# A change to a kernel

A Trainium2 kernel in raw Bass. Each change is traced through the code before it is run; then its result is given, and at the end why.

## The inputs

From the reference program:

~~~python
kernel_name = 'mk_flamingo_gated_d1_seqx_r4_9b02d5'
~~~

The reference program's inputs, by name, type and shape:

~~~text
x: float32 [1, 2048, 256]
ctx_1024: float32 [1, 1601, 256]
g_xattn: float32 [1]
g_ffn: float32 [1]
L0_xattn_ln_l_w: float32 [256]
L0_xattn_ln_l_b: float32 [256]
L0_xattn_ln_c_w: float32 [256]
L0_xattn_ln_c_b: float32 [256]
L0_xattn_Wq: float32 [256, 1024]
L0_xattn_Wkv: float32 [256, 2048]
L0_xattn_Wo: float32 [1024, 256]
L0_xattn_bo: float32 [256]
L0_ffn_w_gate: float32 [768, 256]
L0_ffn_w_up: float32 [768, 256]
L0_ffn_w_down: float32 [256, 768]
~~~

## The kernel

This version passes the check below. Parts that the changes do not touch are left out, as marked.

~~~python
from contextlib import ExitStack
import concourse.bass as bass
from concourse import mybir
ALU = mybir.AluOpType
ACT = mybir.ActivationFunctionType
AX_X = mybir.AxisListType.X
F32 = mybir.dt.float32
F32R = mybir.dt.float32r
I16 = mybir.dt.int16
I32 = mybir.dt.int32
U16T = mybir.dt.uint16
P = 128
N, S, DM = 2048, 1601, 256
H, DH = 16, 64
FF = 768
QB = 32
KT = DM // P
PAIRS = H // 2
NB = 512
NBS = N // NB
# ... lines 21 to 28 stand in the diff
WQ0, WT0 = TAIL0, SEGS - NBS
E_BUFS = 4
EPS = 1e-5
# ... lines 32 to 34 left out
QMAX = 32767.0
# ... lines 36 to 38 left out
U16 = 65536.0
FT = FF // P
WBLK = FF // QB
FC = 2 * NB
FCH = FT * N // FC
def rows_of(st):
    return P if st < ST - 1 else SLAST
def cols_of(b):
    return min(NB, S - b * NB)
class Seg:
    def __init__(self, t0, i=None):
        self.t0, self.i = t0, i
    def count(self, per_segment, c):
        v = per_segment * self.t0 + c
        return v if self.i is None else v + per_segment * UNROLL * self.i
    def next(self):
        return Seg(self.t0 + 1, self.i)
def segment_jobs(t):
    if t == 0:
# ... lines 58 to 63 stand in the diff
    wm = t - WT0
    if p < PAIRS:
        jobs.append((6, ("k", p, t % NBS)))
    elif wm < 3:
        jobs += [(6, ("wT", wm, 0)), (7, ("wT", wm, 1))]
    jobs += [(8, ("y", t - 1, 0)), (10, ("y", t - 1, 1))]
# ... lines 70 to 84 left out
def bank_of(key):
    return JOBS[key] % 2
# ... lines 87 to 89 left out
def attention_ffn(nc, x, ctx_rows, g_xattn, g_ffn, ln_l_w, ln_l_b, ln_c_w, ln_c_b,
                  Wq, Wkv, Wo, bo, w_gate, w_up, w_down, out):
    with ExitStack() as ctx:
        def sb(name, shape, dt=F32, stack=ctx):
            return stack.enter_context(nc.sbuf_tensor(name, shape, dt))
        def sem(name):
            return ctx.enter_context(nc.semaphore(name))
        xacc = sb("xacc", [P, NT, DM])
        z = sb("z", [P, NT, DM])
        ident = sb("ident", [P, P])
        ones = sb("ones", [P, P])
        gates = sb("gates", [P, 2])
# ... lines 102 to 121 stand in the diff
            oT = sb("oT", [P, 2, NB], stack=att)
            wst = sb("wst", [P, 2, 3, KT, P], stack=att)
            wo_raw = sb("wo_raw", [P, 2, DM], stack=att)
# ... lines 125 to 137 stand in the diff
                up = sb("up", [P, FT, N], stack=first)
            ui = sb("ui", [P, FT, N], I16, stack=ffn)
            sb("pad2", [P, (2 * KT * N - FT * N // 2)], stack=ffn)
            ohl = sb("ohl", [P, 2, 2, FT, DM], F32R, stack=ffn)
# ... lines 142 to 150 stand in the diff
        ps_s, ps_o, ps_m = ps[:, 0:4, :], ps[:, 4:6, :], ps[:, 6:8, :]
        sc = ps_s.rearrange("p (a h) n -> p a h n", h=2)
# ... lines 153 to 161 stand in the diff
        job_taken = [sem("job_taken0"), sem("job_taken1")]
# ... lines 163 to 170 stand in the diff
        gi_done, sig_done, su_done = sem("gi_done"), sem("sig_done"), sem("su_done")
        gs_done, gq_done, ui_done, ui_pool, o_done = sem("gs_done"), sem("gq_done"), sem("ui_done"), sem("ui_pool"), sem("o_done")
        oi_done, o_high, o_low = sem("oi_done"), sem("o_high"), sem("o_low")
        f2_ready, f2_out, stored = sem("f2_ready"), sem("f2_out"), sem("stored")
        block = ctx.enter_context(nc.Block())
        def await_job(eng, key, seg=None):
            eng.wait_ge(job_ready[bank_of(key)], place_of(key, seg) + 1)
        def await_taken(eng, key, seg=None):
            eng.wait_ge(job_taken[bank_of(key)], place_of(key, seg) + 1)
        def await_all_taken(eng, keys, seg=None):
            for bank in range(2):
                mine = [key for key in keys if bank_of(key) == bank]
                if mine:
                    await_taken(eng, max(mine, key=JOBS.get), seg)
        def segments(eng, run):
            run(Seg(0))
            with eng.Fori(0, LOOPS) as i:
                for t0 in range(LOOP0, LOOP0 + UNROLL):
                    run(Seg(t0, i))
# ... lines 190 to 196 stand in the diff
            return wgu[:, m, part, :, :].rearrange("p k f -> p (k f)")[:, j * NB:(j + 1) * NB]
        def await_ui(eng, e):
            eng.wait_ge((ui_pool, ui_done)[e % 2], e // 2 + 1)
        @block.sync
        def _(sp):
            for b in range(SB - 1):
# ... lines 203 to 243 left out
        def _(pool):
            pool.memset(ident[:, :], 0.0).then_inc(ident_zero, 1)
            pool.wait_ge(ident_zero, 1)
            pool.affine_select(out=ident[:, :], in_=ident[:, :], compare_op=ALU.not_equal, fill=1.0, base=0,
                               pattern=[[-1, P]], channel_multiplier=1).then_inc(ident_done, 1)
            pool.wait_ge(tanh_done, 1)
# ... lines 250 to 255 stand in the diff
                    p = t0 // NBS
                    pool.wait_ge(w_loaded[p % 2], (p // 2 + 1) * 64 if seg.i is None else (p // 2 + 1) * 64 + 64 * seg.i)
                    if t0 > NBS:
                        await_job(pool, ("y", t0 - NBS - 1, 1), seg)
                    pool.tensor_tensor(wo_g[:, p % 2, :], wo_raw[:, p % 2, :], tg[:, 0:1].to_broadcast([P, DM]),
                                       ALU.mult).then_inc(wo_scaled, 1)
                for st in range(1, ST):
                    r = rows_of(st)
                    pool.wait_ge(clip_done, seg.count(ST, st + 1))
                    if st == 1:
                        if t0 >= 2:
                            await_job(pool, ("den", t0 - 2), seg)
                        a = e_buf[:, (ST * t0) % E_BUFS, 1, :]
                    else:
                        pool.wait_ge(sum_b, seg.count(ST - 1, st - 1))
# ... lines 271 to 281 stand in the diff
                        blocks = wpiece[w].rearrange("p (n e) -> p n e", e=QB)
                        by = wsc[:, w, 2 - n, :].unsqueeze(2).to_broadcast([P, WBLK, QB])
                        pool.wait_ge((w_inverse, w_round)[n], w + 1)
                        pool.tensor_tensor(blocks, blocks, by, ALU.mult).then_inc((w_scaled, w_quant)[n], 1)
            segments(pool, run)
            for e in range(FCH):
# ... lines 288 to 295 stand in the diff
        def _(act):
            act.wait_ge(in_small, 16 * 7)
            nc.scalar.activation(tg[:, :], gates[:, :], ACT.Tanh).then_inc(tanh_done, 1)
            def take_T(key, dst, n, w):
                k = key[2]
# ... lines 301 to 317 stand in the diff
                if b < SB - 1:
                    nc.scalar.copy(vb[:, p % 2, 4 * b:4 * b + 4, :],
                                   ps_m[:, bank_of(key), :].rearrange("p (t n) -> p t n", n=P)).then_inc(job_taken[bank_of(key)], 1)
                else:
                    nc.scalar.copy(vb[0:SLAST, p % 2, ST - 1, :], ps_m[0:SLAST, bank_of(key), 0:P]).then_inc(job_taken[bank_of(key)], 1)
            for b in range(SB):
                for k in range(KT):
# ... lines 325 to 331 stand in the diff
                v_take(None, 0, b)
            def w_take(m, j):
                key = ("wT", m, j)
                await_job(act, key)
                nc.scalar.copy(w_at(m, 0, j), ps_m[:, bank_of(key), :]).then_inc(w_high, 1)
            def run(seg):
                t0 = seg.t0
                for st in range(ST):
                    r, g = rows_of(st), ST * t0 + st
                    act.wait_ge(scores_ready, seg.count(ST, st + 1))
                    if g >= E_BUFS:
# ... lines 343 to 345 left out
                        act.wait_ge(sum_a, back.count(ST - 1, s0))
                        act.wait_ge(sum_b, back.count(ST - 1, s0))
                    nc.scalar.activation(e_buf[0:r, g % E_BUFS, :, :], sc[0:r, g % 2, :, :], ACT.Exp,
                                         scale=float(DH) ** -0.5).then_inc(exp_done, 1)
                    p = t0 // NBS + 1
# ... lines 351 to 358 stand in the diff
                        k_take(seg, p, t0 % NBS)
# ... lines 360 to 377 stand in the diff
                f1_take(c)
            for e in range(FCH):
                f1_take(half + 2 * e)
                f1_take(half + 2 * e + 1)
                if e == 0:
                    act.wait_ge(scale_done, 2)
                    act.wait_ge(h_low, KT * NBS)
# ... lines 385 to 398 stand in the diff
                act.wait_ge(oi_done, g + 1)
                if g >= 2:
                    act.wait_ge(f2_ready, g - 1)
                nc.scalar.copy(ohl[:, g % 2, 0, :, :], oi[:, g % 2, :, :]).then_inc(o_high, 1)
        @block.vector
        def _(dve):
            chain = [0]
            def link(ins):
# ... lines 407 to 472 stand in the diff
                link(top(wsc[:, w, 0, :], blocks))
                link(dve.tensor_scalar(wsc[:, w, 1, :], wsc[:, w, 0, :], 1.0 / WMAX, 1e-12, ALU.mult, ALU.max))
                dve.reciprocal(wsc[:, w, 2, :], wsc[:, w, 1, :]).then_inc(w_inverse, 1)
# ... lines 476 to 493 left out
            def invert(seg, t, c):
                bank, w = bank_of(("den", t)), NB // 4
                await_job(dve, ("den", t), seg)
                ins = dve.reciprocal(rden[:, c * w:(c + 1) * w], ps_m[:, bank, c * w:(c + 1) * w])
                if c == 3:
                    ins.then_inc(job_taken[bank], 1)
            def scale_out(seg, t):
                await_taken(dve, ("den", t), seg)
                dve.wait_ge(pv_done, Seg(t, seg.i).count(ST, ST))
                dve.tensor_tensor(oT[:, t % 2, :], ps_o[:, t % 2, :], rden[:, :], ALU.mult).then_inc(norm_done, 1)
            def add_y(seg, t, half):
                key = ("y", t, half)
                n0 = 4 * (t % NBS) + 2 * half
                await_job(dve, key, seg)
                if seg.t0 <= 4:
                    dve.wait_ge(bias_added, NT)
                dst = xacc[:, n0:n0 + 2, :]
                dve.tensor_tensor(dst, ps_m[:, bank_of(key), :].rearrange("p (t d) -> p t d", d=DM), dst,
                                  ALU.add).then_inc(job_taken[bank_of(key)], 1)
            def run(seg):
                t0 = seg.t0
                p = t0 // NBS + 1
                for st in range(ST):
                    r, g = rows_of(st), ST * t0 + st
                    dve.wait_ge(exp_done, seg.count(ST, st + 1))
                    tile = e_buf[0:r, g % E_BUFS, :, :]
                    dve.tensor_scalar(tile, tile, EXP_LO, EXP_HI, ALU.max, ALU.min).then_inc(clip_done, 1)
                    if st >= 2:
# ... lines 522 to 538 stand in the diff
                            w_scales(w + st)
                        if st in (7, 11):
# ... lines 541 to 623 stand in the diff
                    dve.wait_ge(o_high, g - 1)
                    dve.wait_ge(o_low, g - 1)
                dve.tensor_scalar(oi[:, g % 2, :, :], gt[:, :, DM * g:DM * g + DM], fsc[:, 4, 2:3], None,
                                  ALU.mult).then_inc(oi_done, 1)
# ... lines 628 to 647 left out
        def _(pe):
# ... lines 649 to 674 left out
            def v_job(seg, p, b, at):
                key = ("v", p, b)
                bank = bank_free(key, seg)
                for i, st in enumerate(range(4 * b, min(4 * b + 4, ST))):
                    r = rows_of(st)
                    for k in range(KT):
                        ins = pe.matmul(bank[0:r, P * i:P * i + P], ctxT[:, k, P * st:P * st + r], wst[:, at[0], 2, k, :],
                                        start=(k == 0), stop=(k == KT - 1))
                ins.then_inc(job_ready[bank_of(key)], 1)
            def den_job(seg, t):
                bank = bank_free(("den", t), seg)
                s = Seg(t, seg.i)
                pe.wait_ge(sum_a, s.count(ST - 1, ST - 1))
                pe.wait_ge(sum_b, s.count(ST - 1, ST - 1))
                for h in range(2):
                    ins = pe.matmul(bank[DH * h:DH * h + DH, :], ones[:, 0:DH], acc[:, t % 2, h, :], start=True, stop=True)
                ins.then_inc(job_ready[bank_of(("den", t))], 1)
            def y_job(seg, t, half):
# ... lines 693 to 699 stand in the diff
                    n0 = P * (2 * half + m)
                    ins = pe.matmul(bank[:, DM * m:DM * m + DM], oT[:, t % 2, n0:n0 + P], wo_g[:, p % 2, :], start=True, stop=True)
                ins.then_inc(job_ready[bank_of(key)], 1)
# ... lines 703 to 705 left out
            def scores(seg, st):
                t0, r = seg.t0, rows_of(st)
                g, p = ST * t0 + st, t0 // NBS
                if st == 0:
                    keys = [("k", p, b) for b in range(SB)] if t0 % NBS == 0 and t0 else []
                    await_all_taken(pe, keys + [("q", t0)], seg)
                if t0 == 0 and st % 4 == 0:
                    await_taken(pe, ("k", 0, st // 4))
                if g >= 2:
# ... lines 715 to 721 stand in the diff
                t0, r = seg.t0, rows_of(st)
                g, p = ST * t0 + st, t0 // NBS
                if st % 4 == 0 and t0 % NBS == 0:
                    await_taken(pe, ("v", p, st // 4), seg)
                if st == 0 and t0 >= 2:
                    pe.wait_ge(norm_done, seg.count(1, -1))
                pe.wait_ge(clip_done, seg.count(ST, st + 1))
                for h in range(2):
                    ins = pe.matmul(ps_o[DH * h:DH * h + DH, t0 % 2, :], vb[0:r, p % 2, st, DH * h:DH * h + DH],
# ... lines 731 to 744 stand in the diff
            q_job(None, 0, loaded(0, None))
            for k in range(KT):
                await_taken(pe, ("cT", SB - 1, k))
            for b in range(SB):
# ... lines 749 to 791 left out
            end = Seg(SEGS)
# ... lines 793 to 806 stand in the diff
                return ins
            await_taken(pe, ("y", SEGS - 1, 0))
            await_taken(pe, ("y", SEGS - 1, 1))
            pe.wait_ge(exp_done, ST * SEGS)
# ... lines 811 to 818 stand in the diff
                    ins = pe.transpose(ps[:, j, P * i:P * i + P], z[:, 4 * b + i, P * k:P * k + P], ident[:, :])
# ... lines 820 to 830 stand in the diff
                    ins = split(ps[:, c % 7, :], lambda i: wgu[:, m, i, k, P * f:P * f + P],
# ... lines 832 to 843 stand in the diff
                    pe.wait_ge(f2_out, g - 3)
                for m in range(2):
                    for f in range(FT):
                        ins = split(ps[:, g % 4, DM * m:DM * m + DM], lambda i: ohl[:, g % 2, i, f, P * m:P * m + P],
                                    lambda j: wdT[:, j, f, :], f == 0, f == FT - 1)
# ... lines 849 to 866 left out
~~~

## The check

Each version is built for the chip and then run in the instruction-level simulator with its race detector on. The run must end, and the outputs must be finite and agree with the reference within bounds. A version can fail by a data race, a semaphore race, a deadlock, NaN or inf, wrong values, a read of memory that it has not written, or a refusal by the build. The simulator fills memory that was never written with NaN and refuses most reads of bytes that still belong to an earlier tile.

## Change 1, to the kernel above

~~~diff
--- before.py
+++ after.py
@@ -21,8 +21,8 @@
 NT = N // P
 ST = -(-S // P)
 SLAST = S - (ST - 1) * P
-SPAD = S + 1
 SB = -(-S // NB)
+LN3 = ST + NT
 SEGS = PAIRS * NBS
 LOOP0, LOOPS, UNROLL = 1, 3, 8
 TAIL0 = LOOP0 + LOOPS * UNROLL
@@ -58,6 +58,8 @@
         return [(2, ("lT", 1, 0)), (2, ("lT", 1, 1)), (4, ("q", 1)), (5, ("lT", 2, 0)), (6, ("lT", 2, 1)),
                 (7, ("k", 1, 0)), (9, ("lT", 3, 0)), (10, ("lT", 3, 1)), (11, ("v", 1, 0))]
     jobs = [(1, ("den", t - 1))]
+    if t == SEGS - 1:
+        return jobs + [(6, ("y", t - 1, 0)), (7, ("y", t - 1, 1))]
     if t + 1 < SEGS:
         jobs.append((3, ("q", t + 1)))
     p = t // NBS + 1
@@ -102,20 +104,19 @@
         tg = sb("tg", [P, 2])
         cols = sb("cols", [P, 4, KT])
         bo_t = sb("bo_t", [P, DM])
-        stats = sb("stats", [P, 2, NT, 6])
-        mv = sb("mv", [P, 3, NT, 2])
-        lnt = sb("lnt", [P, 3, 3, NT])
+        stats = sb("stats", [P, LN3 + NT, 6])
+        mv = sb("mv", [P, LN3 + NT, 2])
+        lnt = sb("lnt", [P, 4, LN3 + NT])
         fst = sb("fst", [P, 5, 32])
         wdT = sb("wdT", [P, 2, FT, DM], F32R)
         with ExitStack() as early:
-            kb_even = sb("kb_even", [P, 2, 2, SPAD], F32R, stack=early)
+            ctxT = sb("ctxT", [P, KT, S], stack=early)
         wgu = sb("wgu", [P, 2, 2, KT, FF], F32R)
-        sb("pad", [P, 2 * 2 * SPAD - 4 * KT * FF])
         with ExitStack() as att:
             latT = sb("latT", [P, KT, N], stack=att)
-            ctxT = sb("ctxT", [P, KT, S], stack=att)
             vb = sb("vb", [P, 2, ST, P], stack=att)
-            qb = sb("qb", [P, 2, 2, NB], F32R, stack=att)
+            qb = sb("qb", [P, 2, 2, 2, NB], F32R, stack=att)
+            kb = [sb(name, [P, 2, S], F32R, stack=att) for name in ("kb_even", "kb_odd")]
             e_buf = sb("e_buf", [P, E_BUFS, 2, NB], stack=att)
             acc = sb("acc", [P, 2, 2, NB], stack=att)
             rden = sb("rden", [P, NB], stack=att)
@@ -125,13 +126,12 @@
             wo_g = sb("wo_g", [P, 2, DM], stack=att)
             wdown1 = sb("wdown1", [P, FF], stack=att)
             wsc = sb("wsc", [P, 6, 3, WBLK], stack=att)
-            kb = (kb_even, sb("kb_odd", [P, 2, 2, SPAD], F32R, stack=att))
             e_flat = e_buf[:, :, :, :].rearrange("p a b n -> p (a b n)")
             crow = e_flat[:, 0:ST * DM].rearrange("p (t d) -> p t d", d=DM)
         with ExitStack() as ffn:
             fsc = sb("fsc", [P, 5, 4], stack=ffn)
             frow = sb("frow", [1, 5, 4], stack=ffn)
-            pre = sb("pre", [1, 2], stack=ffn)
+            pre = sb("pre", [1, 5], stack=ffn)
             gt = sb("gt", [P, FT, N], stack=ffn)
             with ExitStack() as first:
                 hT = sb("hT", [P, 2, KT, N], F32R, stack=first)
@@ -142,9 +142,9 @@
             oi = sb("oi", [P, 2, FT, DM], I16, stack=ffn)
         zf = z[:, :, :].rearrange("p t d -> p (t d)")
         hi16 = zf[:, 0:N].bitcast(I16)
-        sg = zf[:, 0:2 * FC].rearrange("p (a n) -> p a n", a=2)
-        gi = zf[:, 2 * FC:3 * FC].bitcast(I16).rearrange("p (a n) -> p a n", a=2)
-        su = zf[:, 3 * FC:4 * FC].bitcast(U16T).rearrange("p (a n) -> p a n", a=2)
+        sg = zf[:, 0:2 * FC].rearrange("p (a f n) -> p a f n", a=2, f=2)
+        gi = zf[:, 2 * FC:3 * FC].bitcast(I16).rearrange("p (a f n) -> p a f n", a=2, f=2)
+        su = zf[:, 3 * FC:4 * FC].bitcast(U16T).rearrange("p (a f n) -> p a f n", a=2, f=2)
         wpiece = [zf[:, FF * n:FF * n + FF] for n in range(5)] + [wdown1[:, :]]
         psum = nc.psum_tensor("ps", [P, 8, NB], F32)
         ps = ctx.enter_context(psum)
@@ -153,9 +153,9 @@
         in_ctx, in_x = [sem(f"in_ctx{b}") for b in range(SB)], [sem(f"in_x{b}") for b in range(NBS)]
         in_small, in_w = sem("in_small"), sem("in_w")
         w_loaded = [sem("w_loaded0"), sem("w_loaded1")]
-        ident_zero, ident_done, const_done = sem("ident_zero"), sem("ident_done"), sem("const_done")
+        ident_zero, ident_done = sem("ident_zero"), sem("ident_done")
         dve_chain = sem("dve_chain")
-        ctx_norm, lat_norm = sem("ctx_norm"), sem("lat_norm")
+        ctx_norm, lat_norm, lat_root, lat_pool = sem("ctx_norm"), sem("lat_norm"), sem("lat_root"), sem("lat_pool")
         w_inverse, w_scaled, w_round, w_quant = sem("w_inverse"), sem("w_scaled"), sem("w_round"), sem("w_quant")
         tanh_done, wo_scaled, bias_added, bias_scaled = sem("tanh_done"), sem("wo_scaled"), sem("bias_added"), sem("bias_scaled")
         job_ready = [sem("job_ready0"), sem("job_ready1")]
@@ -163,8 +163,8 @@
         q_high, k_high, w_high = sem("q_high"), sem("k_high"), sem("w_high")
         scores_ready, exp_done, clip_done, pv_done = sem("scores_ready"), sem("exp_done"), sem("clip_done"), sem("pv_done")
         sum_a, sum_b = sem("sum_a"), sem("sum_b")
-        norm_done = sem("norm_done")
-        h_norm, h_top, hT_ready, h_int, h_high, h_low = sem("h_norm"), sem("h_top"), sem("hT_ready"), sem("h_int"), sem("h_high"), sem("h_low")
+        norm_done, last_norm = sem("norm_done"), sem("last_norm")
+        h_norm, h_top, hT_ready, h_int_a, h_int_v, h_high, h_low = sem("h_norm"), sem("h_top"), sem("hT_ready"), sem("h_int_a"), sem("h_int_v"), sem("h_high"), sem("h_low")
         col_ready, colT_ready, max_ready, bc_ready = sem("col_ready"), sem("colT_ready"), sem("max_ready"), sem("bc_ready")
         scale_done = sem("scale_done")
         f1_ready, f1_out = sem("f1_ready"), sem("f1_out")
@@ -190,7 +190,13 @@
             for t in range(TAIL0, SEGS):
                 run(Seg(t))
         def chunk(a, e):
-            return a[:, e // 2, FC * (e % 2):FC * (e % 2) + FC]
+            f, b = 2 * (e // NBS), e % NBS
+            return a[:, f:f + 2, b * NB:(b + 1) * NB]
+        def h_piece(j):
+            return hi16[:, j * NB:(j + 1) * NB]
+        def f1_place(c):
+            m, c = divmod(c, FT * NBS)
+            return m, c // (2 * NBS) * 2 + c % 2, c // 2 % NBS
         def w_at(m, part, j):
             if m == 2:
                 return wdT[:, part, :, :].rearrange("p f d -> p (f d)")[:, j * NB:(j + 1) * NB]
@@ -250,6 +256,16 @@
             pool.wait_ge(in_small, 16 * 7)
             pool.tensor_scalar(bo_t[:, :], bo_t[:, :], tg[:, 0:1], None, ALU.mult).then_inc(bias_scaled, 1)
             pool.wait_ge(bias_scaled, 1)
+            pool.wait_ge(lat_root, 1)
+            for t in range(4, NT):
+                n = ST + t
+                pool.tensor_scalar(z[:, t, :], xacc[:, t, :], lnt[:, 1, n:n + 1], lnt[:, 3, n:n + 1],
+                                   ALU.mult, ALU.add).then_inc(lat_pool, 1)
+            pool.wait_ge(lat_norm, 4)
+            for t in range(NT):
+                if t == 4:
+                    pool.wait_ge(lat_pool, NT - 4)
+                pool.tensor_tensor(xacc[:, t, :], xacc[:, t, :], bo_t[:, :], ALU.add).then_inc(bias_added, 1)
             def run(seg):
                 t0 = seg.t0
                 if t0 % NBS == 0:
@@ -271,11 +287,6 @@
                         a = acc[0:r, t0 % 2, 1, :]
                     pool.tensor_tensor(acc[0:r, t0 % 2, 1, :], a, e_buf[0:r, (ST * t0 + st) % E_BUFS, 1, :],
                                        ALU.add).then_inc(sum_b, 1)
-                    if t0 == 0 and st % 3 == 0:
-                        b = st // 3 - 1
-                        pool.wait_ge(lat_norm, 4 * b + 4)
-                        for i in range(4):
-                            pool.tensor_tensor(xacc[:, 4 * b + i, :], xacc[:, 4 * b + i, :], bo_t[:, :], ALU.add).then_inc(bias_added, 1)
                     n, at = divmod(st, 6)
                     if WQ0 <= t0 < WT0 and at in (2, 5) and n < 2:
                         w = 2 * (t0 - WQ0) + (0 if at == 2 else 1)
@@ -288,8 +299,8 @@
                 pool.wait_ge(sig_done, e + 1)
                 if e >= 2:
                     pool.wait_ge(gs_done, e - 1)
-                pool.tensor_scalar(su[:, e % 2, :], sg[:, e % 2, :], U16, 1.0, ALU.mult, ALU.mult).then_inc(su_done, 1)
-            pool.wait_ge(scale_done, 4)
+                pool.tensor_scalar(su[:, e % 2, :, :], sg[:, e % 2, :, :], U16, 1.0, ALU.mult, ALU.mult).then_inc(su_done, 1)
+            pool.wait_ge(scale_done, 3)
             for e in range(0, FCH, 2):
                 pool.tensor_scalar(chunk(ui, e), chunk(up, e), fsc[:, 2, 2:3], 1.0, ALU.mult, ALU.mult).then_inc(ui_pool, 1)
         @block.scalar
@@ -301,17 +312,18 @@
                 await_job(act, key)
                 nc.scalar.activation(dst[:, k, key[1] * NB:key[1] * NB + w], ps_m[:, bank_of(key), 0:w], ACT.Identity,
                                      bias=cols[:, n + 1, k:k + 1], scale=cols[:, n, k:k + 1]).then_inc(job_taken[bank_of(key)], 1)
-            def q_take(seg, t):
-                await_job(act, ("q", t), seg)
-                for h in range(2):
-                    nc.scalar.copy(qb[0:DH, t % 2, h, :], ps_m[DH * h:DH * h + DH, bank_of(("q", t)), :]).then_inc(q_high, 1)
+            def q_take(seg, t, heads):
+                for h in heads:
+                    await_job(act, ("q", t), seg)
+                    for half in range(2):
+                        nc.scalar.copy(qb[DH * half:DH * half + DH, t % 2, h, 0, :],
+                                       ps_m[DH * h:DH * h + DH, bank_of(("q", t)), :]).then_inc(q_high, 1)
             def k_take(seg, p, b):
                 w = cols_of(b)
                 await_job(act, ("k", p, b), seg)
                 for h in range(2):
-                    for half in range(2):
-                        nc.scalar.copy(kb[p % 2][DH * half:DH * half + DH, h, 0, b * NB:b * NB + w],
-                                       ps_m[DH * h:DH * h + DH, bank_of(("k", p, b)), 0:w]).then_inc(k_high, 1)
+                    nc.scalar.copy(kb[p % 2][0:DH, h, b * NB:b * NB + w],
+                                   ps_m[DH * h:DH * h + DH, bank_of(("k", p, b)), 0:w]).then_inc(k_high, 1)
             def v_take(seg, p, b):
                 key = ("v", p, b)
                 await_job(act, key, seg)
@@ -325,7 +337,7 @@
                     take_T(("cT", b, k), ctxT, 2, cols_of(b))
             for k in range(KT):
                 take_T(("lT", 0, k), latT, 0, NB)
-            q_take(None, 0)
+            q_take(None, 0, (0, 1))
             for b in range(SB):
                 k_take(None, 0, b)
             for b in range(SB):
@@ -351,8 +363,8 @@
                     if t0 == 0:
                         for b, k in {3: [(1, 0)], 4: [(1, 1)], 7: [(2, 0)], 8: [(2, 1)], 11: [(3, 0)], 12: [(3, 1)]}.get(st, []):
                             take_T(("lT", b, k), latT, 0, NB)
-                    if st == 5 and t0 + 1 < SEGS:
-                        q_take(seg, t0 + 1)
+                    if st in (5, 6) and t0 + 1 < SEGS:
+                        q_take(seg, t0 + 1, (st - 5,))
                     if WT0 <= t0 < WT0 + 3 and st in (8, 9, 12):
                         w_take(t0 - WT0, (8, 9, 12).index(st))
                     if st == (9 if t0 == 0 else 8) and p < PAIRS:
@@ -360,18 +372,17 @@
                     if st == 12 and p < PAIRS:
                         v_take(seg, p, t0 % NBS)
             segments(act, run)
+            act.wait_ge(scale_done, 1)
             for j in range(KT * NBS):
                 k, b = j % KT, j // KT
-                piece = hi16[:, j * NB:(j + 1) * NB]
-                act.wait_ge(hT_ready, max(j, 6) + 1)
-                if j == 0:
-                    act.wait_ge(scale_done, 1)
-                nc.scalar.activation(piece, ps[:, j, :], ACT.Copy, scale=fsc[:, 0, 2:3]).then_inc(h_int, 1)
-                act.wait_ge(h_int, j + 1)
-                nc.scalar.copy(hT[:, 0, k, b * NB:(b + 1) * NB], piece).then_inc(h_high, 1)
+                if k == 0:
+                    act.wait_ge(hT_ready, max(j, 6) + 1)
+                    nc.scalar.activation(h_piece(j), ps[:, j, :], ACT.Copy, scale=fsc[:, 0, 2:3]).then_inc(h_int_a, 1)
+                act.wait_ge((h_int_a, h_int_v)[k], b + 1)
+                nc.scalar.copy(hT[:, 0, k, b * NB:(b + 1) * NB], h_piece(j)).then_inc(h_high, 1)
             half = FT * NBS
             def f1_take(c):
-                m, f, b = c // half, c // NBS % FT, c % NBS
+                m, f, b = f1_place(c)
                 act.wait_ge(f1_ready, c + 1)
                 nc.scalar.copy((gt, up)[m][:, f, b * NB:(b + 1) * NB], ps[:, c % 7, :]).then_inc(f1_out, 1)
             for c in range(half):
@@ -385,14 +396,14 @@
                 if e >= 2:
                     act.wait_ge(su_done, e - 1)
                     act.wait_ge(gs_done, e - 1)
-                nc.scalar.activation(gi[:, e % 2, :], chunk(gt, e), ACT.Copy, scale=fsc[:, 1, 2:3]).then_inc(gi_done, 1)
+                nc.scalar.activation(gi[:, e % 2, :, :], chunk(gt, e), ACT.Copy, scale=fsc[:, 1, 2:3]).then_inc(gi_done, 1)
                 act.wait_ge(gi_done, e + 1)
-                nc.scalar.activation(sg[:, e % 2, :], gi[:, e % 2, :], ACT.Sigmoid, scale=fsc[:, 1, 1:2]).then_inc(sig_done, 1)
-            act.wait_ge(scale_done, 4)
+                nc.scalar.activation(sg[:, e % 2, :, :], gi[:, e % 2, :, :], ACT.Sigmoid, scale=fsc[:, 1, 1:2]).then_inc(sig_done, 1)
+            act.wait_ge(scale_done, 3)
             for e in range(FCH):
                 if e >= 2:
                     act.wait_ge(o_done, e - 1)
-                nc.scalar.activation(gi[:, e % 2, :], chunk(gt, e), ACT.Copy, scale=fsc[:, 3, 2:3]).then_inc(gq_done, 1)
+                nc.scalar.activation(gi[:, e % 2, :, :], chunk(gt, e), ACT.Copy, scale=fsc[:, 3, 2:3]).then_inc(gq_done, 1)
                 if e % 2:
                     nc.scalar.activation(chunk(ui, e), chunk(up, e), ACT.Copy, scale=fsc[:, 2, 2:3]).then_inc(ui_done, 1)
             for g in range(NT // 2):
@@ -407,66 +418,82 @@
                 chain[0] += 1
                 ins.then_inc(dve_chain, 1)
                 dve.wait_ge(dve_chain, chain[0])
-            def layernorm(n, tiles, src, dst, c1, c0, done):
-                r = src[0].shape[0]
-                first, w = tiles[0], len(tiles)
-                for t, a in zip(tiles, src):
-                    ins = dve.bn_stats(stats[0:r, n % 2, t, :], a)
+            def moments(at, src, ready=None):
+                for n, a in enumerate(src):
+                    if ready and n in ready:
+                        dve.wait_ge(ready[n], 16)
+                    ins = dve.bn_stats(stats[0:a.shape[0], at + n, :], a)
                 link(ins)
-                for t in tiles:
-                    ins = dve.bn_aggr(mv[0:r, n, t, :], stats[0:r, n % 2, t, :])
+                for n, a in enumerate(src):
+                    ins = dve.bn_aggr(mv[0:a.shape[0], at + n, :], stats[0:a.shape[0], at + n, :])
                 link(ins)
-                a, y, u = (lnt[0:r, n, j, first:first + w] for j in range(3))
-                link(dve.tensor_scalar(a, mv[0:r, n, first:first + w, 1], c1, c0, ALU.mult, ALU.add))
+            def inverse_root(*spans):
+                for first, end, c1, c0 in spans:
+                    ins = dve.tensor_scalar(lnt[:, 0, first:end], mv[:, first:end, 1], c1, c0, ALU.mult, ALU.add)
+                link(ins)
+                a, y, u = (lnt[:, j, spans[0][0]:spans[-1][1]] for j in range(3))
                 link(dve.tensor_scalar(y.bitcast(I32), a.bitcast(I32), 1, None, ALU.logical_shift_right))
                 link(dve.tensor_scalar(y.bitcast(I32), y.bitcast(I32), -1.0, ROOT_MAGIC, ALU.mult, ALU.add))
                 for _ in range(NEWTON):
                     link(dve.tensor_tensor(u, y, y, ALU.mult))
                     link(dve.scalar_tensor_tensor(out=u, in0=u, scalar=-0.5, in1=a, op0=ALU.mult, op1=ALU.mult))
                     link(dve.scalar_tensor_tensor(out=y, in0=u, scalar=1.5, in1=y, op0=ALU.add, op1=ALU.mult))
-                for t, a, b in zip(tiles, src, dst):
-                    dve.tensor_scalar(b, a, mv[0:r, n, t, 0:1], lnt[0:r, n, 1, t:t + 1], ALU.subtract, ALU.mult).then_inc(done, 1)
-            def context_norm(b):
-                tiles = range(4 * b, min(4 * b + 4, ST))
-                rows = [crow[0:rows_of(t), t, :] for t in tiles]
-                dve.wait_ge(in_ctx[b], 16)
-                layernorm(0, tiles, rows, rows, 1.0, EPS, ctx_norm)
-            def latent_norm(b):
-                tiles = range(4 * b, 4 * b + 4)
-                dve.wait_ge(in_x[b], 16)
-                layernorm(1, tiles, [xacc[:, t, :] for t in tiles], [z[:, t, :] for t in tiles], 1.0 + EPS, EPS * EPS, lat_norm)
+            def normalise(at, src, dst, done):
+                for n, (a, b) in enumerate(zip(src, dst)):
+                    r = a.shape[0]
+                    dve.tensor_scalar(b, a, mv[0:r, at + n, 0:1], lnt[0:r, 1, at + n:at + n + 1],
+                                      ALU.subtract, ALU.mult).then_inc(done, 1)
             def top(dst, src):
                 return dve.tensor_reduce(dst, src, AX_X, ALU.max, apply_absolute_value=True)
-            def ffn_norm(b):
-                tiles = range(4 * b, 4 * b + 4)
-                layernorm(2, tiles, [xacc[:, t, :] for t in tiles], [z[:, t, :] for t in tiles], 1.0, EPS, h_norm)
-                dve.wait_ge(h_norm, 4 * b + 4)
-                top(fst[:, 0, b:b + 1], z[:, 4 * b:4 * b + 4, :].rearrange("p t d -> p (t d)")).then_inc(h_top, 1)
-            dve.memset(ones[:, :], 1.0).then_inc(const_done, 1)
-            for b in range(SB):
-                context_norm(b)
-            latent_norm(0)
-            def q_low(seg, t):
+            def ffn_norm(b, piece):
+                at = LN3 + 4 * b
+                rows = [xacc[:, t, :] for t in range(4 * b, 4 * b + 4)]
+                if piece == 0:
+                    moments(at, rows)
+                elif piece == 1:
+                    inverse_root((at, at + 4, 1.0, EPS))
+                elif piece == 2:
+                    normalise(at, rows, [z[:, t, :] for t in range(4 * b, 4 * b + 4)], h_norm)
+                else:
+                    dve.wait_ge(h_norm, 4 * b + 4)
+                    top(fst[:, 0, 2 * b:2 * b + 2], z[:, 4 * b:4 * b + 4, :].rearrange("p (a t) d -> p a (t d)", a=2)).then_inc(h_top, 1)
+            link(dve.memset(ones[:, :], 1.0))
+            link(dve.memset(mv[:, ST - 1, :], 1.0))
+            crows = [crow[0:rows_of(t), t, :] for t in range(ST)]
+            lrows = [xacc[:, t, :] for t in range(NT)]
+            waits = {4 * b: in_ctx[b] for b in range(SB)}
+            waits[ST] = in_x[0]
+            moments(0, crows + lrows[0:4], waits)
+            twice = (1.0 + EPS, EPS * EPS)
+            inverse_root((0, ST, 1.0, EPS), (ST, ST + 4, *twice))
+            normalise(0, crows[0:4], crows[0:4], ctx_norm)
+            normalise(4, crows[4:], crows[4:], ctx_norm)
+            normalise(ST, lrows[0:4], [z[:, t, :] for t in range(4)], lat_norm)
+            moments(ST + 4, lrows[4:], {4 * b: in_x[b + 1] for b in range(NBS - 1)})
+            inverse_root((ST + 4, LN3, *twice))
+            dve.scalar_tensor_tensor(out=lnt[:, 3, ST + 4:LN3], in0=mv[:, ST + 4:LN3, 0], scalar=-1.0,
+                                     in1=lnt[:, 1, ST + 4:LN3], op0=ALU.mult, op1=ALU.mult).then_inc(lat_root, 1)
+            def q_low(seg, t, h):
                 bank = bank_of(("q", t))
-                for h in range(2):
-                    dve.wait_ge(q_high, 2 * (t if seg is None else seg.t0 + 1) + 1 + h + (0 if seg is None or seg.i is None else 2 * UNROLL * seg.i))
-                    ins = dve.tensor_tensor(qb[DH:P, t % 2, h, :], ps_m[DH * h:DH * h + DH, bank, :],
-                                            qb[0:DH, t % 2, h, :].bitcast(F32), ALU.subtract)
-                ins.then_inc(job_taken[bank], 1)
-            def k_low(seg, p, b, h):
-                w, bank = cols_of(b), bank_of(("k", p, b))
-                done = 4 * (b + (p * NBS if seg is None else seg.t0 - seg.t0 % NBS + NBS)) + 2 * h + 2
-                dve.wait_ge(k_high, done + (0 if seg is None or seg.i is None else 4 * UNROLL * seg.i))
                 for half in range(2):
                     lo, hi = DH * half, DH * half + DH
-                    ins = dve.tensor_tensor(kb[p % 2][lo:hi, h, 1, b * NB:b * NB + w], ps_m[DH * h:DH * h + DH, bank, 0:w],
-                                            kb[p % 2][lo:hi, h, 0, b * NB:b * NB + w].bitcast(F32), ALU.subtract)
+                    dve.wait_ge(q_high, (seg.next().count(4, 0) if seg else 0) + 2 * h + half + 1)
+                    ins = dve.tensor_tensor(qb[lo:hi, t % 2, h, 1, :], ps_m[DH * h:DH * h + DH, bank, :],
+                                            qb[lo:hi, t % 2, h, 0, :].bitcast(F32), ALU.subtract)
                 if h == 1:
                     ins.then_inc(job_taken[bank], 1)
-            q_low(None, 0)
+            def k_low(seg, p, b):
+                w, bank = cols_of(b), bank_of(("k", p, b))
+                for h in range(2):
+                    done = 2 * (b + (p * NBS if seg is None else seg.t0 - seg.t0 % NBS + NBS)) + h + 1
+                    dve.wait_ge(k_high, done + (0 if seg is None or seg.i is None else 2 * UNROLL * seg.i))
+                    ins = dve.tensor_tensor(kb[p % 2][DH:P, h, b * NB:b * NB + w], ps_m[DH * h:DH * h + DH, bank, 0:w],
+                                            kb[p % 2][0:DH, h, b * NB:b * NB + w].bitcast(F32), ALU.subtract)
+                ins.then_inc(job_taken[bank], 1)
+            for h in range(2):
+                q_low(None, 0, h)
             for b in range(SB):
-                for h in range(2):
-                    k_low(None, 0, b, h)
+                k_low(None, 0, b)
             def w_scales(w):
                 blocks = wpiece[w].rearrange("p (n e) -> p n e", e=QB)
                 dve.wait_ge(in_w, 64)
@@ -522,17 +549,16 @@
                         add_a(seg, st - 1)
                     elif st == 0 and t0 >= 1:
                         add_a(Seg(t0 - 1, seg.i), ST - 1)
-                    if t0 >= 1 and 3 <= st <= 6:
-                        invert(seg, t0 - 1, st - 3)
-                    if st == 7 and t0 >= 1:
+                    last = t0 == SEGS - 1
+                    for c in ((), range(4))[t0 >= 1]:
+                        if st == (2 + c // 2 if last else 3 + c):
+                            invert(seg, t0 - 1, c)
+                    if st == (4 if last else 7) and t0 >= 1:
                         scale_out(seg, t0 - 1)
-                    if t0 == 0 and st in (0, 3, 7):
-                        latent_norm(1 + st // 3)
-                    if st == (6 if t0 == 0 else 8) and t0 + 1 < SEGS:
-                        q_low(seg, t0 + 1)
-                    k_step = 10 if t0 == 0 else 9
-                    if k_step <= st < k_step + 2 and p < PAIRS:
-                        k_low(seg, p, t0 % NBS, st - k_step)
+                    if st in (7, 8) and t0 + 1 < SEGS:
+                        q_low(seg, t0 + 1, st - 7)
+                    if st == (10 if t0 == 0 else 9) and p < PAIRS:
+                        k_low(seg, p, t0 % NBS)
                     if WQ0 <= t0 < WT0:
                         w = 2 * (t0 - WQ0)
                         if st < 2:
@@ -541,83 +567,100 @@
                             w_integers(w + st // 11)
                     if WT0 <= t0 < WT0 + 3 and st in (9, 10):
                         w_low(t0 - WT0, st - 9)
-                    if st == 10 and t0 >= 1:
+                    if st == (7 if last else 10) and t0 >= 1:
                         add_y(seg, t0 - 1, 0)
-                    if st == 12 and t0 >= 1:
+                    if st == (8 if last else 12) and t0 >= 1:
                         add_y(seg, t0 - 1, 1)
                     if WT0 <= t0 < WT0 + 3 and st == 12:
                         w_low(t0 - WT0, 2)
-                    if t0 >= SEGS - 2 and st == 0:
-                        await_taken(dve, ("y", SEGS - NBS + t0 - (SEGS - 2), 1))
-                        ffn_norm(t0 - (SEGS - 2))
+                    for first, b in {SEGS - 2: [(0, 0)], SEGS - 1: [(0, 1), (9, 2)]}.get(t0, []):
+                        if st == first:
+                            for half in range(2):
+                                await_taken(dve, ("y", SEGS - NBS + b, half))
+                        if first <= st < first + 4:
+                            ffn_norm(b, st - first)
             segments(dve, run)
             end = Seg(SEGS)
             add_a(Seg(SEGS - 1), ST - 1)
-            for c in range(4):
-                invert(end, SEGS - 1, c)
-            scale_out(end, SEGS - 1)
-            await_taken(dve, ("y", SEGS - 2, 1))
-            await_taken(dve, ("y", SEGS - 2, 0))
-            ffn_norm(2)
-            add_y(end, SEGS - 1, 0)
-            add_y(end, SEGS - 1, 1)
-            await_taken(dve, ("y", SEGS - 1, 0))
-            await_taken(dve, ("y", SEGS - 1, 1))
-            ffn_norm(3)
-            def scale_of(n, pieces, pre):
-                top(fsc[:, n, 0:1], fst[:, n, 0:pieces]).then_inc(col_ready, 1)
-                dve.wait_ge(colT_ready, n + 1)
-                link(top(frow[:, n, 0:1], ps[0:1, 7, 0:P]))
-                link(dve.scalar_tensor_tensor(out=frow[:, n, 1:2], in0=frow[:, n, 0:1], scalar=1.0 / QMAX, in1=pre,
-                                              op0=ALU.mult, op1=ALU.mult))
-                link(dve.tensor_scalar(frow[:, n, 2:3], frow[:, n, 1:2], 1e-12, None, ALU.max))
-                link(dve.reciprocal(frow[:, n, 3:4], frow[:, n, 2:3]))
-                dve.tensor_tensor(frow[:, n, 3:4], frow[:, n, 3:4], pre, ALU.mult).then_inc(max_ready, 1)
-                dve.wait_ge(bc_ready, n + 1)
-                dve.tensor_copy(fsc[:, n, 1:3], ps[:, 7, 0:2]).then_inc(scale_done, 1)
-                dve.wait_ge(scale_done, n + 1)
-            dve.wait_ge(h_top, NBS)
-            scale_of(0, NBS, ones[0:1, 0:1])
+            t = SEGS - 1
+            den_bank, w = bank_of(("den", t)), NB // 2
+            await_job(dve, ("den", t))
+            dve.wait_ge(pv_done, ST * SEGS)
+            for half in range(2):
+                part = slice(w * half, w * half + w)
+                ins = dve.reciprocal(rden[:, part], ps_m[:, den_bank, part])
+                if half == 0:
+                    link(ins)
+                else:
+                    ins.then_inc(job_taken[den_bank], 1)
+                    await_taken(dve, ("den", t))
+                dve.tensor_tensor(oT[:, t % 2, part], ps_o[:, t % 2, part], rden[:, part], ALU.mult).then_inc(last_norm, 1)
+            for half in range(2):
+                add_y(end, t, half)
+                await_taken(dve, ("y", t, half))
+                n = NT - 4 + 2 * half
+                moments(LN3 + n, [xacc[:, n, :], xacc[:, n + 1, :]])
+            for piece in (1, 2, 3):
+                ffn_norm(NBS - 1, piece)
+            def scale_of(n, w, pieces, turn):
+                top(fsc[:, n:n + w, 0], fst[:, n:n + w, 0:pieces]).then_inc(col_ready, 1)
+                dve.wait_ge(colT_ready, turn + 1)
+                real, row = pre[:, n:n + w], [frow[:, n:n + w, j] for j in range(4)]
+                link(top(row[0], ps[0:1, 7, 0:P * w].rearrange("p (w q) -> p w q", q=P)))
+                link(dve.scalar_tensor_tensor(out=row[1], in0=row[0], scalar=1.0 / QMAX, in1=real, op0=ALU.mult, op1=ALU.mult))
+                link(dve.tensor_scalar(row[2], row[1], 1e-12, None, ALU.max))
+                link(dve.reciprocal(row[3], row[2]))
+                dve.tensor_tensor(row[3], row[3], real, ALU.mult).then_inc(max_ready, 1)
+                dve.wait_ge(bc_ready, turn + 1)
+                dve.tensor_copy(fsc[:, n:n + w, 1:3], ps[:, 7, 0:2 * w].rearrange("p (w q) -> p w q", q=2)).then_inc(scale_done, 1)
+                dve.wait_ge(scale_done, turn + 1)
+            dve.memset(pre[:, :], 1.0).then_inc(h_top, 1)
+            dve.wait_ge(h_top, NBS + 1)
+            scale_of(0, 1, 2 * NBS, 0)
+            link(dve.tensor_scalar(pre[:, 1:3], pre[:, 1:3], frow[:, 0, 2:3], None, ALU.mult))
+            def h_integers(j):
+                dve.wait_ge(hT_ready, max(j, 6) + 1)
+                dve.tensor_scalar(h_piece(j), ps[:, j, :], fsc[:, 0, 2:3], None, ALU.mult).then_inc(h_int_v, 1)
+            h_integers(1)
             for j in range(KT * NBS):
                 k, b = j % KT, j // KT
+                if k == 0 and b + 1 < NBS:
+                    h_integers(j + 3)
                 dve.wait_ge(h_high, j + 1)
-                dve.tensor_tensor(hT[:, 1, k, b * NB:(b + 1) * NB], hi16[:, j * NB:(j + 1) * NB],
+                dve.tensor_tensor(hT[:, 1, k, b * NB:(b + 1) * NB], h_piece(j),
                                   hT[:, 0, k, b * NB:(b + 1) * NB].bitcast(F32), ALU.subtract).then_inc(h_low, 1)
-            half = FT * NBS
-            def f1_top(m, c):
-                dve.wait_ge(f1_out, half * m + c + 1)
-                return top(fst[:, 1 + m, c:c + 1], (gt, up)[m][:, c // NBS, c % NBS * NB:(c % NBS + 1) * NB])
-            for c in range(half):
-                ins = f1_top(0, c)
+            pieces = FT * NBS
+            def f1_top(m, e):
+                dve.wait_ge(f1_out, pieces * m + 2 * e + 2)
+                return top(fst[:, 1 + m, 2 * e:2 * e + 2], chunk((gt, up)[m], e))
+            for e in range(FCH):
+                ins = f1_top(0, e)
             link(ins)
-            x_scale = frow[:, 0, 2:3]
-            scale_of(1, half, x_scale)
-            link(dve.tensor_scalar(pre[:, 0:1], frow[:, 1, 2:3], 1.0 / U16, None, ALU.mult))
+            scale_of(1, 1, pieces, 1)
+            link(dve.tensor_scalar(pre[:, 3:4], frow[:, 1, 2:3], 1.0 / U16, None, ALU.mult))
             for e in range(FCH):
-                f1_top(1, 2 * e)
-                up_top = f1_top(1, 2 * e + 1)
+                up_top = f1_top(1, e)
                 if e == FCH - 1:
                     link(up_top)
                 dve.wait_ge(su_done, e + 1)
-                dve.tensor_tensor(chunk(gt, e), gi[:, e % 2, :], su[:, e % 2, :], ALU.mult).then_inc(gs_done, 1)
+                dve.tensor_tensor(chunk(gt, e), gi[:, e % 2, :, :], su[:, e % 2, :, :], ALU.mult).then_inc(gs_done, 1)
                 if e >= 1:
                     dve.wait_ge(gs_done, e)
-                    top(fst[:, 3, e - 1:e], chunk(gt, e - 1))
-            scale_of(2, half, x_scale)
+                    top(fst[:, 3, 2 * e - 2:2 * e], chunk(gt, e - 1))
             dve.wait_ge(gs_done, FCH)
-            link(top(fst[:, 3, FCH - 1:FCH], chunk(gt, FCH - 1)))
-            scale_of(3, FCH, pre[:, 0:1])
-            link(dve.tensor_tensor(pre[:, 1:2], frow[:, 3, 2:3], frow[:, 2, 2:3], ALU.mult))
+            link(top(fst[:, 3, pieces - 2:pieces], chunk(gt, FCH - 1)))
+            scale_of(2, 2, pieces, 2)
+            link(dve.tensor_tensor(pre[:, 4:5], frow[:, 3, 2:3], frow[:, 2, 2:3], ALU.mult))
             for e in range(FCH):
                 dve.wait_ge(gq_done, e + 1)
                 await_ui(dve, e)
-                dve.tensor_tensor(chunk(gt, e), gi[:, e % 2, :], chunk(ui, e), ALU.mult).then_inc(o_done, 1)
+                dve.tensor_tensor(chunk(gt, e), gi[:, e % 2, :, :], chunk(ui, e), ALU.mult).then_inc(o_done, 1)
                 if e >= 1:
                     dve.wait_ge(o_done, e)
-                    top(fst[:, 4, e - 1:e], chunk(gt, e - 1))
+                    top(fst[:, 4, 2 * e - 2:2 * e], chunk(gt, e - 1))
             dve.wait_ge(o_done, FCH)
-            link(top(fst[:, 4, FCH - 1:FCH], chunk(gt, FCH - 1)))
-            scale_of(4, FCH, pre[:, 1:2])
+            link(top(fst[:, 4, pieces - 2:pieces], chunk(gt, FCH - 1)))
+            scale_of(4, 1, pieces, 3)
             link(dve.tensor_tensor(fsc[:, 4, 3:4], fsc[:, 4, 1:2], tg[:, 1:2], ALU.mult))
             def out_integers(g):
                 if g >= 2:
@@ -693,7 +736,10 @@
                 key = ("y", t, half)
                 bank = bank_free(key, seg)
                 s = Seg(t, seg.i)
-                pe.wait_ge(norm_done, s.count(1, 1))
+                if t == SEGS - 1:
+                    pe.wait_ge(last_norm, half + 1)
+                else:
+                    pe.wait_ge(norm_done, s.count(1, 1))
                 p = t // NBS
                 pe.wait_ge(wo_scaled, p + 1 if seg.i is None else p + 1 + 2 * seg.i)
                 for m in range(2):
@@ -715,7 +761,7 @@
                     pe.wait_ge(exp_done, seg.count(ST, st - 1))
                 for h in range(2):
                     for part in range(2):
-                        ins = pe.matmul(sc[0:r, g % 2, h, :], kb[p % 2][:, h, part, P * st:P * st + r], qb[:, t0 % 2, h, :],
+                        ins = pe.matmul(sc[0:r, g % 2, h, :], kb[p % 2][:, h, P * st:P * st + r], qb[:, t0 % 2, h, part, :],
                                         start=(part == 0), stop=(part == 1))
                 ins.then_inc(scores_ready, 1)
             def values(seg, st):
@@ -731,14 +777,16 @@
                                     e_buf[0:r, g % E_BUFS, h, :], start=(st == 0), stop=(st == ST - 1))
                 ins.then_inc(pv_done, 1)
             pe.wait_ge(ident_done, 1)
-            pe.wait_ge(const_done, 1)
             for b in range(SB):
                 tiles = range(4 * b, min(4 * b + 4, ST))
                 pe.wait_ge(ctx_norm, tiles[-1] + 1)
                 for k in range(KT):
                     transposes(("cT", b, k), [(rows_of(t), crow[0:rows_of(t), t, P * k:P * k + P]) for t in tiles])
             def lat_transpose(b, k):
-                pe.wait_ge(lat_norm, 4 * b + 4)
+                if b == 0:
+                    pe.wait_ge(lat_norm, 4)
+                else:
+                    pe.wait_ge(lat_pool, 4 * b)
                 transposes(("lT", b, k), [(P, z[:, 4 * b + i, P * k:P * k + P]) for i in range(4)])
             for k in range(KT):
                 lat_transpose(0, k)
@@ -793,14 +841,16 @@
             den_job(end, SEGS - 1)
             y_job(end, SEGS - 1, 0)
             y_job(end, SEGS - 1, 1)
-            def spread_max(n):
-                if n:
-                    pe.wait_ge(scale_done, n)
-                pe.wait_ge(col_ready, n + 1)
-                pe.transpose(ps[0:1, 7, 0:P], fsc[:, n, 0:1], ident[:, :]).then_inc(colT_ready, 1)
-            def spread_scale(n):
-                pe.wait_ge(max_ready, n + 1)
-                pe.matmul(ps[:, 7, 0:2], ones[0:1, :], frow[:, n, 2:4], start=True, stop=True).then_inc(bc_ready, 1)
+            def spread_max(n, w, turn):
+                if turn:
+                    pe.wait_ge(scale_done, turn)
+                pe.wait_ge(col_ready, turn + 1)
+                for j in range(w):
+                    ins = pe.transpose(ps[0:1, 7, P * j:P * j + P], fsc[:, n + j, 0:1], ident[:, :])
+                ins.then_inc(colT_ready, 1)
+            def spread_scale(n, w, turn):
+                pe.wait_ge(max_ready, turn + 1)
+                pe.matmul(ps[:, 7, 0:2 * w], ones[0:1, :], frow[:, n:n + w, 2:4], start=True, stop=True).then_inc(bc_ready, 1)
             def split(out_ap, lhs, rhs, first, last):
                 for n, (i, j) in enumerate(((0, 0), (0, 1), (1, 0))):
                     ins = pe.matmul(out_ap, lhs(i), rhs(j), start=(first and n == 0), stop=(last and n == 2))
@@ -811,8 +861,8 @@
             for j in range(KT * NBS):
                 k, b = j % KT, j // KT
                 if j == KT * NBS - 1:
-                    spread_max(0)
-                    spread_scale(0)
+                    spread_max(0, 1, 0)
+                    spread_scale(0, 1, 0)
                     pe.wait_ge(scale_done, 1)
                 pe.wait_ge(h_norm, 4 * b + 4)
                 for i in range(4):
@@ -820,11 +870,11 @@
                 ins.then_inc(hT_ready, 1)
             half = FT * NBS
             for c in range(2 * half):
-                m, f, b = c // half, c // NBS % FT, c % NBS
-                if c < NBS:
+                m, f, b = f1_place(c)
+                if c < 2 * NBS and c % 2 == 0:
                     pe.wait_ge(h_low, KT * b + KT)
                 if c < 7:
-                    pe.wait_ge(h_int, c + 1)
+                    pe.wait_ge((h_int_a, h_int_v)[c % 2], c // 2 + 1)
                 else:
                     pe.wait_ge(f1_out, c - 6)
                 for k in range(KT):
@@ -832,12 +882,12 @@
                                 lambda j: hT[:, j, k, b * NB:(b + 1) * NB], k == 0, k == KT - 1)
                 ins.then_inc(f1_ready, 1)
                 if c == half + 1:
-                    spread_max(1)
+                    spread_max(1, 1, 1)
                 if c == half + 2:
-                    spread_scale(1)
-            for n in (2, 3, 4):
-                spread_max(n)
-                spread_scale(n)
+                    spread_scale(1, 1, 1)
+            for turn, n, w in ((2, 2, 2), (3, 4, 1)):
+                spread_max(n, w, turn)
+                spread_scale(n, w, turn)
             for g in range(NT // 2):
                 pe.wait_ge(o_low, g + 1)
                 if g >= 4:
~~~

### Trace

1. Hunks in order.
 - Constants: `SPAD` goes, `LN3 = ST + NT` = 13+16 = 29. Segment 31's y jobs move to steps 6 and 7.
 - SBUF: `stats`, `mv`, `lnt` become 45 rows; `ctxT` moves under `wgu`; `qb` gains a part axis, `kb` loses one; `pre` is 5 wide.
 - Views `sg`, `gi`, `su`, `chunk`, `f1_place`, `h_piece` are reshaped.
 - Semaphores: `const_done` goes; `lat_root`, `lat_pool`, `last_norm`, `h_int_a`, `h_int_v` come.
 - Pool: normalises latent tiles 4..15 and adds the bias before the segments.
 - ACT: `q_take` by head, `k_take` one copy per head, half of the hT integers.
 - DVE: layernorm split into pieces, `q_low`/`k_low` redone, tail and `scale_of` regrouped.
 - PE: waits, score operands, `spread_max`/`spread_scale` by turn.

2. Space. Before: `kb_even` 6408 (`wgu` plus pad), `ctxT` 3202, `qb` 2048, `kb_odd` 6408 = 18066 words. After: `wgu` 6144, `qb` 4096, `kb` 6404 = 16644. Persistent growth is 78-6+36 = 108 words. The attention stage shrinks. The ffn stage loses 264 words of base and gains about 111. Closed.

3. Does `wgu` overwrite a live `ctxT`? The last reader is the job ("v",7,3) in segment 27. ACT's `v_take` waits for that job at st 12, and `w_take` first writes `wgu` in segment 28 on the same ACT queue. PE matmuls complete in program order per the Trainium skill's TensorE page. DVE's low parts follow `w_high`. Closed.

4. Layernorm. `moments(0, crows + lrows[0:4], waits)` fills `mv` rows 0..16. Row 12 has only 65 partitions written by `bn_aggr`; `link(dve.memset(mv[:, ST - 1, :], 1.0))` supplies the rest before `inverse_root` reads all 128. The second call fills rows 17..28, with waits at n = 0, 4, 8 for `in_x[1..3]`. Pool's n = ST+t runs 17..28 and reads `lnt` rows 1 and 3 after `lat_root` 1. It computes x·r − mean·r, the same value. The Vector page's stale scalar hazard is met by links before the consumers.

5. Does the bias disturb a live read? `xacc` 0..3 wait `lat_norm` 4; tiles 4..15 wait `lat_pool` 12, and DVE's `bn_stats` of them precede `lat_root`. `bias_added` reaches 16, which `add_y` awaits. PE block b=1 waits `lat_pool` 4, b=3 waits 12. `const_done` is covered: PE first reads `ones` in `den_job`, after `sum_a`, which DVE increments after the linked memset.

6. Scores. `kb` holds k_hi in partitions 0:64 and k_lo in 64:128; `qb` holds q_hi in both halves of part 0 and q_lo in both halves of part 1. Two 128-row matmuls give all four products. Counts: q has 4 increments per segment, `seg.next().count(4, 0)` is 4 for t0=0 and 4(t0+1)+32i in the loop. k has 2 per block; for t0=5, `done` = 2·9+h+1, matching 9 earlier blocks. Closed.

7. PSUM reads. `q_low` h=0, half=0 waits only for q_high 1 while ACT's second copy may still read the same bank and quadrants. In segments DVE is at st 7 and has waited for exp(7), issued behind both `q_take` calls on ACT's FIFO, so they are apart. For `q_low(None, 0, 0)` no such wait is printed. Both accesses are reads, so no bytes change, but the Trainium skill's PSUM page counts reads against reads as a collision on silicon. By schedule, DVE first does 12 `bn_stats`, 12 `bn_aggr` and a linked Newton chain, while ACT needs only the block-0 transposes, which start from `lat_norm` 4. Overlap is unlikely, not excluded. This remains a risk.

8. Segment 0 banks. If the jobs alternate in list order, ("lT",2,1) at step 6 shares the bank of ("q",1), now released by DVE at st 8 instead of 6. Does PE block before issuing scores(8)? That depends on how far scores run ahead, in the left-out PE lines. Two score slots and the wait `seg.count(ST, st - 1)` allow two ahead: scores(8) needs only exp(6). With one ahead it would hang. The old schedule already let step 10 wait for a k released at st 11. The printed lines do not decide it.

9. Segment 31: den at step 1, inverted at st 2 and 3; `scale_out` at st 4; y at steps 6 and 7, added at st 7 and 8; block 2's norm from st 9. Each consumer follows its job by one step and each job needs only earlier DVE steps. `ffn_norm` for b=2 writes zf 2048..3071, weight pieces 2 and 3, consumed in segment 29. Block 3 writes piece 4's bytes after segment 30. Closed.

10. End. `last_norm` half+1 covers oT columns 0:256, then 256:512, exactly `n0 = P * (2 * half + m)`. The second y of the list shares den's bank, and `job_taken` is incremented before it. `moments` rows 41..44 fit 45.

11. hT. ACT takes banks 0, 2, 4, 6 and DVE 1, 3, 5, 7. DVE issues integers 1, then 3, 5, 7 at j = 0, 2, 4, before waiting for the matching `h_high`. `h_piece` overlays z tiles 0..7, whose transposes are among the first seven, and each writer waits at least hT_ready 7. PE's c<7 waits match bank j=c by parity.

12. F1. c = 2e, 2e+1 give f = 2(e//4)+{0,1}, b = e%4, equal to `chunk`. `f1_top` waits 2e+2. `h_low` waits for c = 0, 2, 4, 6 cover b = 0..3.

13. Scales. Turns 0..3 have widths 1, 1, 2, 1, so `scale_done` ends at 4; printed waiters ask for 1, 2, 3. `h_top` gets four plus the `pre` memset = 5. `pre` 1 and 2 become the x scale, 3 the gate scale over U16, 4 the product, as before. `fst` needs 24 of 32 columns. The 3-D `frow` operand carries 2w values, the output's count. No printed line waits for 5.

14. Weighing. No printed line shows a certain failure. The open risks are the segment 0 bank wait of step 8 and the initial read pair of step 7, both turning on unseen lines or timing. The riskiest new access is the Pool-written z and bias-added `xacc`, closed by `pool.wait_ge(lat_pool, NT - 4)` and `pe.wait_ge(lat_pool, 4 * b)`. A pass is forecast, with deadlock next.

Verdict before the run: it passes the check (chance of passing: 57 in 100).

### Result

The version failed with a data race.

~~~text
PsumBankConflict: PSUM bank conflict (core 0): DVE READ(ps) and the earlier Activation READ(ps) both use PSUM bank 6, partitions 0-31, and nothing orders them: the earlier instruction is Activation instruction #13 and engine DVE is only synchronized with Activation instructions through #12.
Prior Instruction I-1274 : ACT TensorCopy out=[dt.float32r@qb_set+262144:[[4096, 64], [1, 512]]] in=[dt.float32@ps_set+3072:[[4096, 64], [1, 512]]]  update:S[q_high]++1
Current Instruction I-3349 : DVE TensorTensor wait:S[q_high]>=1 out=[dt.float32r@qb_set+512:[[4096, 64], [1, 512]]] in=[dt.float32@ps_set+3072:[[4096, 64], [1, 512]], dt.float32@qb_set:[[4096, 64], [1, 512]]] op=AluOpType.subtract 
~~~

## Trying a fix

Step 7 found this fault. In `q_low(None, 0, 0)` DVE I-3349 waits only for `q_high` 1, while ACT I-1274, the head's second copy, still reads bank 6, partitions 0-31. Both halves must wait for `2 * h + 2`, the head's last copy.

~~~diff
--- before.py
+++ after.py
@@ -478,5 +478,5 @@
                 for half in range(2):
                     lo, hi = DH * half, DH * half + DH
-                    dve.wait_ge(q_high, (seg.next().count(4, 0) if seg else 0) + 2 * h + half + 1)
+                    dve.wait_ge(q_high, (seg.next().count(4, 0) if seg else 0) + 2 * h + 2)
                     ins = dve.tensor_tensor(qb[lo:hi, t % 2, h, 1, :], ps_m[DH * h:DH * h + DH, bank, :],
                                             qb[lo:hi, t % 2, h, 0, :].bitcast(F32), ALU.subtract)
~~~

Head 0 now waits for `q_high` 2 and head 1 for 4, so ACT has finished each head's two reads before DVE starts; the other head lies in other quadrants. ACT issues both copies in a row behind one job, so no new cycle arises. `k_low` has one ACT copy per head and needs nothing. The wait of job ("lT", 2, 1) on `q_low` at st 8 may still deadlock in left-out lines. Chance of passing: 62 in 100.

The patched version passed the check.

The passing run confirms that the missing order was the fault, and the patch cures it; the patched version was not run on a chip. It also mends head 1's first read, which waited for 3 of 4. The second half already waited for `2 * h + 2`. What is given up is the overlap of a head's first subtraction with its second copy in the prologue. The forecast's deadlock was a guess at left-out lines and did not occur.

## Why change 1 failed

The rule, in the message and the Trainium skill's PSUM page: two engines, even two readers, need an order on one bank and quadrant. By that page an overlap on a chip raises `PSUM_COLLISION` and mostly returns wrong data; whether the reads overlap there was not run. Before the change, one copy per head sent the next copy to other quadrants, and the two-copy `k_take` was guarded by a wait for both.

The trace in hindsight. Step 7 found the pair but left it as a risk, although the printed lines decide it. "Both accesses are reads, so no bytes change" holds for the bank alone: by the PSUM page that the step itself cites, colliding readers mostly get wrong data, so `qb` could receive it. "Overlap is unlikely, not excluded" replaced the question of order with an estimate of timing, though the race detector asks whether anything orders the pair. The step showed that the `exp_done` protection exists only in the segments, which should have decided it.

Step 14 therefore misranked: it said that no printed line shows a certain failure, and put an undecided hang next to a pass. The segment 0 schedule behind step 8, with its jobs and the step of each release, is unchanged in the patched version, which passed, so that hang did not occur in the simulator. Step 13 overlooks DVE's own `dve.wait_ge(scale_done, turn + 1)`, which asks for 4 in the last turn; that count is reached, so nothing turns on it.

To carry over. When a change makes one engine read a PSUM region several times and signal after each read, check that something orders each of those reads against another engine's access to the same bank and quadrants. A wait for the first signal does not order the later reads; a wait for the last signal, or for one on a later compute instruction of the same engine's queue, does. Two reads count as a conflict, and likely timing is not an order.
